# Perceiver layer: cross-attention, self-attention and a gated expert feed-forward

A Trainium2 kernel in raw Bass, and a series of changes to it. Each change is traced through the code, then its result is given.

With `NB` = 4, `SB` = 4, `NC` = 16 and `STEPS` = 32, TensorE, the scalar engine and the vector engine walk 128 cross-attention steps, two per loop iteration, with the items of `G.products` among and just after them, and then the self-attention and expert items of `G.rest`; GPSIMD takes one step per iteration. Context chunks and the `wk` and `wv` weights after `PRE` pass through the four slots of `M.stage` in the order of `G.staged`; SP loads a slot after `part_free` has confirmed that the item four places earlier is finished. The scalar engine's `split_hi` copies each item's high part. For context chunks the vector engine (even) or GPSIMD (odd) then subtracts to get the remainder in `ctxT[:, 1]`, and GPSIMD waits on `whi_done` before it handles a weight. TensorE forms keys, scores, transposes and weighted values from these, and explicit semaphores such as `filled`, `chi_done`, `clo_even`, `whi_done`, `k_psum` and `t_psum` order all engines.

## The inputs

The reference program's inputs, by name, type and shape:

~~~text
x: float32 [4, 128, 512]
ctx_1024: float32 [4, 2048, 512]
L0_xattn_Wq: float32 [512, 1024]
L0_xattn_bq: float32 [1024]
L0_xattn_Wk: float32 [512, 1024]
L0_xattn_bk: float32 [1024]
L0_xattn_Wv: float32 [512, 1024]
L0_xattn_bv: float32 [1024]
L0_xattn_Wo: float32 [1024, 512]
L0_xattn_bo: float32 [512]
L0_attn_head_mask: float32 [16]
L0_attn_qkv_w: float32 [1536, 512]
L0_attn_qkv_b: float32 [1536]
L0_attn_fc_w: float32 [512, 512]
L0_attn_fc_b: float32 [512]
L0_ffn_sim_matrix: float32 [512, 16]
L0_ffn_gates: float32 [16]
L0_ffn_q_proj: float32 [16, 512, 128]
L0_ffn_k_proj: float32 [16, 512, 128]
L0_ffn_v_proj: float32 [16, 512, 128]
L0_ffn_o_proj: float32 [16, 128, 512]
~~~

## The kernel

This version passes the check below. Parts that the changes do not touch are left out, as marked.

~~~python
import math
from collections import deque, namedtuple
from contextlib import ExitStack
import concourse.bass as bass
from concourse import mybir
F32 = mybir.dt.float32
F32R = mybir.dt.float32r
I32 = mybir.dt.int32
ALU = mybir.AluOpType
ACT = mybir.ActivationFunctionType
AX = mybir.AxisListType
P = 128
BANK = 512
EPS = 1e-5
STAGE_SLOTS = 4
class Shapes:
    def __init__(self, x, ctx, gates):
        self.NB, self.TQ, self.D = x.shape
        self.S = ctx.shape[1] * P
        self.C = self.D // P
        self.E = gates.shape[0]
        self.H, self.HD = 16, 64
        self.HW = self.H * self.HD
        self.NP = self.H // 2
        self.SB = self.S // BANK
        self.NC = self.S // P
        self.HALF = self.NP // 2
LN_STEPS = ("stats_done", "mv_done", "var_done", "std_done", "rstd_done", "xn_done")
def make_identity(nc, pool, ident, sem):
    nc.gpsimd.memset(ident[:], 0.0).then_inc(sem, 1)
    pool.wait_ge(sem, 1)
    nc.gpsimd.affine_select(out=ident[:], in_=ident[:], compare_op=ALU.not_equal, fill=1.0, base=0,
                            pattern=[[-1, P]], channel_multiplier=1).then_inc(sem, 1)
class Shared:
    def __init__(self, ctx, nc, Z):
        sb = lambda name, shape, dt=F32: ctx.enter_context(nc.sbuf_tensor(name, shape, dt))
        self.ident = sb("ident", [P, P])
        self.x2 = sb("x2", [P, Z.NB * Z.D])
        self.wv_at = nc.sbuf_base
        self.wv = sb("wv", [P, 2, Z.C, BANK], F32R)
        self.wk = sb("wk", [P, 2, 2, Z.C, P], F32R)
        self.stage = sb("stage", [P, STAGE_SLOTS, Z.D])
        self.gate = sb("gate", [P, 4, Z.E])
        self.stats, self.mv = sb("stats", [P, Z.NB * 6]), sb("mv", [P, Z.NB * 2])
def weight_parts(Z, M, item, raw):
    if item[0] == "wk":
        return raw.rearrange("p (k n) -> p k n", k=Z.C), M.wk[:, item[1] % 2, 0], M.wk[:, item[1] % 2, 1]
    return raw, M.wv[:, 0, item[2]], M.wv[:, 1, item[2]]
SELF_HD = 32
SELF_ORDER = (0, 1, 3, 2)
NEG = -3e38
NORM_EPS = 1e-12
EG = 4
Cross = namedtuple("Cross", "xs k_psum pv_done v_psum stats_done chunk_lo")
NO_BANK = ("ln", "lr", "gate", "gc", "const", "cs", "sr", "wt", "ee", "en")
TAIL_STEPS = {108: "lr0", 110: "lr1", 112: "lr2", 114: "lr3", 116: "lr4", 118: "gate ln0", 120: "sx0", 122: "ln1", 124:
              "sx1", 126: "ln2", 128: "sx2", 131: "sk0", 133: "sq0 tq0", 134: "sv0 sq1 const tk0", 135: "sk1"}
TAIL = """sl00 sl01 sl02 tk1 sr00 sr01 sv1 tq1 sp00 sl03 sr02 sx3 sp01 sl10 sq3 sr03 sr10 sp02 sl11 sk3 sp03 sp10 tq3 tk3 cs sw0 sv3 sl12
# ... lines 59 to 61 left out
def items_of(names):
    items = []
    for name in names.split():
        kind = name.rstrip("0123456789")
        items.append((kind,) + tuple(int(d) for d in name[len(kind):]))
    return items
class Plan:
    LAG_EXP, LAG_TURN, LAG_WEIGH = 5, 6, 8
    def __init__(self, Z):
        NB, NC, NP, SB, C = Z.NB, Z.NC, Z.NP, Z.SB, Z.C
        self.STEPS = NP * SB
        self.TOTAL = NB * self.STEPS
        self.LAST = self.TOTAL + 7
        self.HALVES = 2 * NB
        half = self.STEPS // 2
        self.products = {t: [] for t in range(self.LAST + 1)}
        for h in range(1, self.HALVES):
            for n in range(NC):
                self.products[half * h + (4 if n < 5 else 6 if n < 11 else 8)].append(("v", h, n))
        self.outs = []
        for b in range(NB):
            at = b * self.STEPS
            groups = [(at + 25, 0, 4), (at + 40, 4, 8)]
            if b == NB - 1:
# ... lines 86 to 88 left out
        for t, names in TAIL_STEPS.items():
            self.products[t] = items_of(names) + self.products[t] if t == self.LAST else self.products[t] + items_of(names)
        self.outs = [x for t in self.products for x in self.products[t] if x[0] == "o"]
        self.rest = items_of(TAIL)
        self.rest += self.experts()
        self.first = []
        for j, chunks in enumerate(((0, 1, 2), (3, 4), (5,), (6, 7), (8,), (9, 10), (11,), (12, 13), (14,), (15,))):
            self.first += [("v", 0, n) for n in chunks]
            if j == 0:
                self.first.append(("x",))
# ... lines 99 to 103 left out
        def place(x):
            if x[0] in NO_BANK or x in self.bank:
                return
            for y in [x[:2] + (r,) for r in range(4)] if x[0] == "sl" else [x]:
                place_one(y)
        at = {x: n for n, x in enumerate(self.rest)}
        def place_one(x):
            if x in at:
                banks.remove(soonest := min(banks, key=lambda bank: at.get(last[bank], -1)))
                banks.appendleft(soonest)
            bank = banks.popleft()
            banks.append(bank)
            self.bank[x], self.earlier[x], last[bank] = bank, last.get(bank), x
            counts[x[0]] = counts.get(x[0], 0) + 1
            self.nth[x] = counts[x[0]]
        for x in self.first:
            if x[0] == "v":
                place(x)
        for t in range(self.LAST + 1):
            if t % 2 == 0:
                for x in [("k", t), ("k", t + 1)] * (t < self.TOTAL) + self.products[t] + self.products[t + 1]:
                    place(x)
        banks.extend((3, 4, 5, 6, 7))
        last.update({3: ("t", 0), 4: ("t", 1), 5: ("t", 0), 6: ("t", 1), 7: ("a",)})
        for x in self.rest:
            place(x)
        units = [x for t in self.products for x in self.products[t] if x[0] == "sl"] + [x for x in self.rest if x[0] == "sl"]
        self.unit = {x[1:]: n for n, x in enumerate(units)}
        self.rank = {b: n for n, b in enumerate(SELF_ORDER)}
        self.y_last = {x[1]: self.nth[x] for x in self.rest if x[0] == "y"}
        outs = [x for x in self.rest if x[0] == "eo"]
        self.last_out = {x[2]: n for n, x in enumerate(outs)}
        self.same_rows = {x: [z for z in outs[:n] if z[2] == x[2]][-1] for n, x in enumerate(outs) if any(z[2] == x[2] for z in outs[:n])}
        work = [(2 - self.STEPS, ("ctx", 0, n)) for n in range(NC)]
        work += [(SB * i - 3, ("wk", i)) for i in range(2, NB * NP)]
        work += [(half * h - 6 + c, ("wv", h, c)) for h in range(1, self.HALVES) for c in range(C)]
        work += [(self.STEPS * b + (-3 if n < 6 else -2 if n < 9 else -1 if n < 12 else 0), ("ctx", b, n))
                 for b in range(1, NB) for n in range(NC)]
        work += [(self.TOTAL - 3 + n // 2, ("ctx", NB, n)) for n in range(NC)]
        work.sort(key=lambda w: (w[0], ("ctx", "wk", "wv").index(w[1][0]), w[1]))
        self.staged = [x for _, x in work]
        self.slot = {x: n % STAGE_SLOTS for n, x in enumerate(self.staged)}
        self.filled = {x: 16 * (n // STAGE_SLOTS + 1) for n, x in enumerate(self.staged)}
        self.weight_count, self.splits = {}, {t: [] for t in range(self.LAST + 1)}
        for t, x in work:
            if x[0] != "ctx":
                self.weight_count[x] = len(self.weight_count) + 1
            if t >= 0:
                self.splits[t].append(x)
        self.LAST_WEIGHT = len(self.weight_count)
        loads = [(work[max(n - STAGE_SLOTS, 0)][0], 0, n, x) for n, x in enumerate(self.staged)]
        loads += [(SB * i - 3, 1, i, ("q", i)) for i in range(2, NB * NP)]
        loads += [(half * k + (9 if k % 2 == 0 else 10), 2, k, ("wo", k)) for k in range(1, 2 * NB)]
        self.loads = [x for *_, x in sorted(loads[NC:])]
    def group(self, n):
        return SELF_ORDER[2 * n:2 * n + 2]
    def experts(self):
        rest = []
        follow = {(4, 0): [("wt", 7)], (5, 0): [("wt", 8)], (6, 0): [("wt", 9)], (7, 0): [("wt", 10)], (8, 0): [("wt", 11)],
                  (8, 1): [("eq", 0), ("eq", 1)], (8, 3): [("es",)], (9, 0): [("wt", 12)], (9, 1): [("ee",)], (9, 3): [("en",)],
                  (10, 0): [("wt", 13)], (10, 1): [("ep",)], (11, 0): [("wt", 14)],
                  (11, 1): [("ea", SELF_ORDER[0])], (11, 2): [("ea", SELF_ORDER[1])], (11, 3): [("ea", SELF_ORDER[2])]}
        for m in range(4, 12):
            for n, b in enumerate(SELF_ORDER):
                rest += [("y", m, b)] + follow.get((m, n), [])
        outs = [("eo", m, b, e) for m in range(12, 16) for pair in (SELF_ORDER[:2], SELF_ORDER[2:]) for e in range(EG) for b in pair]
        for n, x in enumerate(outs):
            rest += [x] + [("ea", SELF_ORDER[3])] * (n == 1) + [("wt", 15)] * (n == 2)
        return rest
PRE = [("wv", 0, c) for c in range(4)] + [("wk", 0), ("wk", 1)]
class Tail:
    KINDS = ("sx", "sq", "sk", "sv", "tq", "tk", "sl", "sp", "sw", "sf", "sh", "sim", "gl", "y", "eq", "es", "ep", "ea", "eo")
    def __init__(self, ctx, nc, Z, M, G, ps, W, kst_at, prob_at, wo_at, pT_at, v_at):
        self.nc, self.Z, self.M, self.G, self.ps, self.W = nc, Z, M, G, ps, W
        NB, C, D, E = Z.NB, Z.C, Z.D, Z.E
        KB = 1024
        at = lambda name, shape, where, dt=F32: nc.alloc_sbuf_tensor_at("t_" + name, shape, dt, offset=where)
        sb = lambda name, shape, dt=F32: ctx.enter_context(nc.sbuf_tensor("t_" + name, shape, dt))
        sem = lambda name: ctx.enter_context(nc.semaphore("t_" + name))
        self.H, self.HD, self.R = 16, SELF_HD, P // SELF_HD
        H, HD, R = self.H, self.HD, self.R
# ... lines 185 to 207 left out
        def part(name, shape, dt=F32):
            where, small[0] = small[0], small[0] + -(-4 * math.prod(shape[1:]) // 32) * 32
            return at(name, shape, where, dt)
# ... lines 211 to 243 left out
    BY_POOL = (0, 1, 2, 13, 14, 15)
    def weight(self, m):
        block = slice(m % 4 * BANK, (m % 4 + 1) * BANK)
        return self.W[:, 0, :, block], self.W[:, 1, :, block]
    def weight_ready(self, eng, m):
        eng.wait_ge(self.whi_done, m + 1)
        if m in self.BY_POOL:
            eng.wait_ge(self.wlo_pool, self.BY_POOL.index(m) + 1)
        else:
            eng.wait_ge(self.wlo_dve, len([n for n in range(m) if n not in self.BY_POOL]) + 1)
    def tokens(self, b):
        return slice(b * P, (b + 1) * P)
    def bank(self, item):
        return self.ps[:, self.G.bank[item]]
    def sync(self, sp, X, projections, fc_b, qkv_b, out):
        G, NB = self.G, self.Z.NB
        sp.wait_ge(X.k_psum, G.TOTAL)
        for n in range(3):
            sp.dma_start(self.bias[:, n], qkv_b[n:n + 1].broadcast_to([P, self.Z.D])).then_inc(self.bias_in, 16)
        sp.dma_start(self.bias[:, 3], fc_b.rearrange("(a d) -> a d", a=1).broadcast_to([P, self.Z.D])).then_inc(self.bias_in, 16)
        sp.wait_ge(X.pv_done, 2 * G.TOTAL)
        for m in range(16):
            if m >= 3:
# ... lines 267 to 273 left out
    def pool_begin(self, pool, head_mask, head_maskT, gates):
        pool.dma_start(self.hm_b[:], head_mask.rearrange("(a d) -> a d", a=1).broadcast_to([P, self.H])).then_inc(self.hm_in, 16)
        pool.dma_start(self.hmT[:], head_maskT).then_inc(self.hm_in, 16)
        pool.dma_start(self.M.gate[:, 0], gates.rearrange("(a e) -> a e", a=1).broadcast_to([P, self.Z.E])).then_inc(self.gate_in, 16)
    def pool(self, pool, X, item, sim_matrix):
# ... lines 279 to 299 left out
        elif kind == "const":
            pool.wait_ge(X.pv_done, 2 * G.TOTAL)
            pool.dma_start(self.sm[:], sim_matrix.rearrange("(c p) e -> p c e", p=P)).then_inc(self.sim_in, 16)
            nc.gpsimd.memset(self.ones[:], 1.0).then_inc(self.const_done, 1)
# ... lines 304 to 314 left out
    def tensor(self, pe, X, item, bank_free):
# ... lines 316 to 318 left out
        C, R, HD, W, E = Z.C, self.R, self.HD, self.W, Z.E
# ... lines 320 to 326 left out
        def passes(out, a, w, terms):
            for n, (i, j, c) in enumerate(terms):
                mm = nc.tensor.matmul(out, a(i, c), w(j, c), start=n == 0, stop=n == len(terms) - 1)
            return mm
        def turn(parts):
            for n, part in enumerate(parts):
                mm = nc.tensor.transpose(ps[:, n * P:(n + 1) * P], part, ident[:])
            return mm
# ... lines 335 to 423 left out
    def logits(self, pe, b, bank_free):
        G, R, HD = self.G, self.R, self.HD
# ... lines 426 to 437 left out
    def scalar(self, act, X, item):
        nc, G, Z, kind = self.nc, self.G, self.Z, item[0]
        C, R = Z.C, self.R
        nth = G.nth.get(item, 0)
        if kind == "sx":
            b = item[1]
            act.wait_ge(self.psum[kind], nth)
            if nth == 1:
                act.wait_ge(X.v_psum, Z.NC * G.HALVES)
            nc.scalar.copy(self.xT[:, 0, :, self.tokens(b)], self.bank(item).rearrange("p (c t) -> p c t", c=C)).then_inc(self.xhi_done, 1)
        elif kind == "tk":
# ... lines 449 to 503 left out
    def step(self, dve, ins):
        self.steps += 1
        ins.then_inc(self.chain, 1)
        dve.wait_ge(self.chain, self.steps)
    def root(self, dve, x, y, part):
        V, E = self.nc.vector, x.shape[-1]
        bits, near, minus = self.bits[:, :E], self.near[:, :E], self.minus[:, :E]
        if part == 0:
            V.tensor_scalar(minus, x, -0.5, None, ALU.mult)
            self.step(dve, V.tensor_scalar(bits, x.bitcast(I32), 1, None, ALU.logical_shift_right))
            self.step(dve, V.tensor_scalar(y.bitcast(I32), bits, -1, 0x5F3759DF, ALU.mult, ALU.add))
        else:
            self.step(dve, V.tensor_tensor(near, y, y, ALU.mult))
            self.step(dve, V.tensor_tensor(near, near, minus, ALU.mult))
            self.step(dve, V.scalar_tensor_tensor(y, near, 1.5, y, ALU.add, ALU.mult))
    def vector(self, dve, X, item):
        nc, G, Z, M, kind = self.nc, self.G, self.Z, self.M, item[0]
        V, C, R, E, NB = nc.vector, Z.C, self.R, Z.E, Z.NB
# ... lines 522 to 534 left out
        elif kind == "lr":
            rows = slice(0, NB - 1)
            if item[1] == 0:
# ... lines 538 to 541 left out
                self.step(dve, V.tensor_scalar(self.var[:, rows], mv[:, rows, 1], EPS, None, ALU.add))
            else:
                self.root(dve, self.var[:, rows], self.rstd[:, rows], item[1] - 1)
        elif kind == "sx":
# ... lines 546 to 676 left out
    def gating(self, dve, item):
        V, NB, E, G = self.nc.vector, self.Z.NB, self.Z.E, self.G
# ... lines 679 to 726 left out
    def gating_end(self, dve, item):
        V = self.nc.vector
        ranks = slice(2 * item[1], 2 * item[1] + 2)
        g = lambda n: self.g[:, n, ranks]
        g1 = lambda n: self.g1[:, n, ranks]
        step = lambda ins: self.step(dve, ins)
        wide = lambda a: a[:, :, None].broadcast_to([P, 2, self.Z.E])
        dve.wait_ge(self.gexp_done, item[1] + 1)
        step(V.tensor_tensor(g(14), g(11), g(13), ALU.mult))
        step(V.tensor_reduce(g1(6), g(14), AX.X, ALU.add))
        step(V.reciprocal(g1(7), g1(6)))
        V.tensor_tensor(self.rw[:, ranks], g(14), wide(g1(7)), ALU.mult).then_inc(self.rw_done, 1)
    def use_product(self, dve, item):
        V, G, NB = self.nc.vector, self.G, self.Z.NB
# ... lines 741 to 748 left out
        for j in range(EG):
            e = eg * EG + j
            y, w = ps[:, j * P:(j + 1) * P], self.rw[:, k, e:e + 1]
            if eg == 0:
                ins = V.tensor_scalar(acc[:, b, j], y, w, None, ALU.mult)
            else:
                ins = V.scalar_tensor_tensor(acc[:, b, j], y, w, acc[:, b, j], ALU.mult, ALU.add)
            ins.then_inc(self.out["y"], 1)
# ... lines 757 to 762 left out
def layer(nc, Z, M, x, ctx_in, Wq, bq, Wk, bk, Wv, bv, Wo, bo, q_s, self_w, qkv_b, fc_b, head_mask, head_maskT, gates,
          sim_matrix, projections, out):
    NB, C, NP, S, SB, NC, D, HD, HALF, HW = Z.NB, Z.C, Z.NP, Z.S, Z.SB, Z.NC, Z.D, Z.HD, Z.HALF, Z.HW
    TOK = NB * P
    SCALE = HD ** -0.5
    ROUNDS = 2 * SB
    G = Plan(Z)
    TOTAL, LAST, STEPS = G.TOTAL, G.LAST, G.STEPS
    SCB, TB, OB = 3, 5, 7
    QBUFS = 2
    SLOTS = 6
    with ExitStack() as ctx:
        sb = lambda name, shape, dt=F32: ctx.enter_context(nc.sbuf_tensor("b_" + name, shape, dt))
        at = lambda name, shape, where, dt=F32: nc.alloc_sbuf_tensor_at("b_" + name, shape, dt, offset=where)
        sem = lambda name: ctx.enter_context(nc.semaphore("b_" + name))
        ps = ctx.enter_context(nc.psum_tensor("b_ps", [P, 8, BANK], F32))
# ... lines 779 to 782 left out
        V = sb("V", [P, NC, BANK])
# ... lines 784 to 835 left out
        def chunk_lo(eng, b, n):
            eng.wait_ge(clo_even, NC // 2 * b + n // 2 + 1)
            if n > 0:
                eng.wait_ge(clo_odd, NC // 2 * b + (n + 1) // 2)
        def outs_of(k):
            return [n for n, (_, b, first, _) in enumerate(G.outs) if 2 * b + first // HALF == k]
        def half_bank(t, half):
            return SCB + 2 * (t % 2) + half
        def weight_lo(eng, item):
            if item in PRE:
                eng.wait_ge(pre_lo, PRE.index(item) + 1)
            else:
                eng.wait_ge(wlo_done, G.weight_count[item])
        X = Cross(xs=xs, k_psum=k_psum, pv_done=pv_done, v_psum=v_psum, stats_done=stats_done, chunk_lo=chunk_lo)
        def part_free(eng, item):
            kind = item[0]
            if kind == "ctx":
                eng.wait_ge((clo_even, clo_odd)[item[2] % 2], NC // 2 * item[1] + item[2] // 2 + 1)
            else:
                eng.wait_ge(wlo_done, G.weight_count[item])
        @block.sync
        def _(sp):
            def load(item):
                n = G.staged.index(item)
                if n >= STAGE_SLOTS:
                    part_free(sp, G.staged[n - STAGE_SLOTS])
                slot = G.slot[item]
                src = {"ctx": lambda: ctx_in[item[1], item[2]] if item[1] < NB else self_w[item[2]], "wk": lambda: Wk[item[1] % NP],
                       "wv": lambda: Wv[item[1] % 2, :, item[2] * BANK:(item[2] + 1) * BANK]}[item[0]]()
                sp.dma_start(M.stage[:, slot], src).then_inc(filled[slot], 16)
            def load_q(i):
                b, j = divmod(i, NP)
                if b == 0:
                    sp.wait_ge(q_stored[j % QBUFS], 32 * (j // QBUFS + 1))
                if i >= 2:
                    sp.wait_ge(s_psum, 2 * SB * (i - 1))
                sp.dma_start(q[:, i % 2].bitcast(F32), q_s[:, j, :, b * P:(b + 1) * P].rearrange("l d t -> d l t")
                             ).then_inc(q_in[i % 2], 16)
# ... lines 874 to 883 left out
            for i in range(2):
                sp.dma_start(raw[C + i], Wk[i]).then_inc(pre_in[C + i], 16)
            for n in range(4, NC):
                load(("ctx", 0, n))
            sp.dma_start(bkT[:], bk.rearrange("(j p) -> p j", p=P), allow_slow_non_contiguous=True).then_inc(bias_in, 16)
# ... lines 889 to 893 left out
            for item in G.loads:
                if item[0] == "q":
                    load_q(item[1])
                elif item[0] == "wo":
                    k = item[1]
                    sp.wait_ge(o_psum, outs_of(k - 1)[-1] + 1)
                    sp.dma_start(wo[:], Wo[:, k % 2 * HALF:(k % 2 + 1) * HALF]).then_inc(wo_in, 16)
                else:
                    load(item)
            tail.sync(sp, X, projections, fc_b, qkv_b, out)
        @block.gpsimd
        def _(pool):
# ... lines 906 to 908 left out
            tail.pool_begin(pool, head_mask, head_maskT, gates)
            def chunk_rest(b, n):
                pool.wait_ge(chi_done, NC * b + n + 1)
                raw_chunk = M.stage[:, G.slot["ctx", b, n]].rearrange("p (c t) -> p c t", c=C)
                nc.gpsimd.tensor_tensor(ctxT[:, 1, :, n * P:(n + 1) * P], raw_chunk,
                                        ctxT[:, 0, :, n * P:(n + 1) * P].bitcast(F32), ALU.subtract).then_inc(clo_odd, 1)
            chunk_rest(0, 1)
            chunk_rest(0, 3)
            for j in range(NP):
                if 2 * j + 5 < NC:
                    chunk_rest(0, 2 * j + 5)
                pool.wait_ge(qlo_done, j + 1)
                for l, src in enumerate((qhi, qlo)):
# ... lines 922 to 926 left out
            for t in range(LAST + 1):
                for item in G.splits[t]:
                    if item[0] == "ctx":
                        if item[2] % 2:
                            chunk_rest(item[1], item[2])
                    else:
                        pool.wait_ge(whi_done, G.weight_count[item])
                        source, hi, lo = weight_parts(Z, M, item, M.stage[:, G.slot[item]])
# ... lines 935 to 942 left out
        def _(pe):
            def bank_free(item):
# ... lines 945 to 950 left out
                elif kind == "v":
                    pe.wait_ge(v_out, NC * old[1] + old[2] + 1)
                elif kind == "o":
                    pe.wait_ge(o_out, G.outs.index(old) + 1)
                elif kind == "t":
                    pe.wait_ge((te_done, to_done)[old[1]], TOTAL)
                elif kind == "a":
                    pe.wait_ge(o_free, NB * NP)
                else:
                    pe.wait_ge(tail.out[kind], G.nth[old] * (EG if kind == "y" else 1))
            def value_chunk(item):
                _, h, n = item
# ... lines 963 to 972 left out
            def out_product(item):
                _, b, first, last = item
                bank_free(item)
                pe.wait_ge(wo_in, 16 * (2 * b + first // HALF + 1))
                pe.wait_ge(attn_done, NP * b + last)
                for i in range(first, last):
                    mm = nc.tensor.matmul(ps[:, G.bank[item]], attnT[:, i], wo[:, i % HALF], start=i == first, stop=i == last - 1)
                mm.then_inc(o_psum, 1)
            def keys(t):
                b, s, i = t // STEPS, t % SB, t // SB
                bank_free(("k", t))
                if t % STEPS < SB:
                    chunk_lo(pe, b, SB * s + SB - 1)
                if s == 0:
                    weight_lo(pe, ("wk", i))
                terms = [(a, w, k) for a, w in ((0, 0), (1, 0), (0, 1)) for k in range(C)]
                for m, (a, w, k) in enumerate(terms):
                    mm = nc.tensor.matmul(ps[:, G.bank["k", t]], wk[:, i % 2, w, k], ctxT[:, a, k, s * BANK:(s + 1) * BANK],
                                          start=m == 0, stop=m == len(terms) - 1)
                mm.then_inc(k_psum, 1)
# ... lines 993 to 1010 left out
            def transpose_probs(w):
                i, s = divmod(w, SB)
                for half in range(2):
                    pe.wait_ge(exp_done, 2 * w + 2)
                    pe.wait_ge(s_out, min(2 * (w + G.LAG_TURN - 1) + half + 1, 2 * TOTAL))
                    if w >= 2:
                        pe.wait_ge((te_done, to_done)[half], w - 1)
                    for m in range(4):
                        c, h = 4 * s + 2 * half + m // 2, m % 2
                        mm = nc.tensor.transpose(ps[:, half_bank(w, half), m * P:(m + 1) * P], prob[:, i % 2, h, c * P:(c + 1) * P], ident[:])
                    mm.then_inc(t_psum, 1)
            def weigh(w):
                i, s = divmod(w, SB)
                for half in range(2):
# ... lines 1025 to 1031 left out
                    pe.wait_ge((te_done, to_done)[half], w + 1)
                    pe.wait_ge(v_out, NC * (i // HALF) + 4 * s + 2 * half + 2)
                    for m in range(4):
                        c, h = 4 * s + 2 * half + m // 2, m % 2
                        col = (i % HALF * 2 + h) * HD
                        mm = nc.tensor.matmul(ps[h * HD:(h + 1) * HD, OB, 0:P], V[:, c, col:col + HD], pT[:, (2 * w + half) % SLOTS, m],
                                              start=c == 0, stop=c == NC - 1)
                    mm.then_inc(pv_done, 1)
            pe.wait_ge(id_ready, 2)
            for item in G.first:
                if item[0] == "v":
                    value_chunk(item)
                elif item[0] == "x":
                    for b in range(NB):
# ... lines 1046 to 1050 left out
                        mm.then_inc(xT_psum, 1)
                else:
                    j = item[1]
                    if j == 0:
# ... lines 1055 to 1063 left out
            for t in range(0, LAST + 1, 2):
                w = t - G.LAG_TURN
                if t < TOTAL:
                    keys(t)
                    keys(t + 1)
                if 1 <= t <= TOTAL:
                    scores(t - 1)
                if t < TOTAL:
                    scores(t)
                if 0 <= w < TOTAL:
                    transpose_probs(w)
                if w >= 2:
                    weigh(w - 2)
                    weigh(w - 1)
                if 0 <= w < TOTAL:
                    transpose_probs(w + 1)
                for item in G.products[t] + G.products[t + 1]:
                    if item[0] == "v":
                        value_chunk(item)
                    elif item[0] == "o":
                        out_product(item)
                    else:
                        tail.tensor(pe, X, item, bank_free)
            for item in G.rest:
                tail.tensor(pe, X, item, bank_free)
        @block.scalar
        def _(act):
            def split_hi(item):
                slot = G.slot[item]
                act.wait_ge(filled[slot], G.filled[item])
                if item[0] == "ctx":
                    _, b, n = item
                    if b > 0:
                        act.wait_ge(k_psum, STEPS * b - SB + n // SB + 1)
                        act.wait_ge(v_psum, NC * (2 * b - 1) + n + 1)
                    nc.scalar.copy(ctxT[:, 0, :, n * P:(n + 1) * P], M.stage[:, slot].rearrange("p (c t) -> p c t", c=C)
                                   ).then_inc(chi_done, 1)
                    return
                if item[0] == "wk":
                    act.wait_ge(k_psum, SB * (item[1] - 1))
                else:
                    act.wait_ge(v_psum, NC * item[1])
                source, hi, _ = weight_parts(Z, M, item, M.stage[:, slot])
                nc.scalar.copy(hi, source).then_inc(whi_done, 1)
            def pre_split(n):
                act.wait_ge(pre_in[n], 16)
                source, hi, _ = weight_parts(Z, M, PRE[n], raw[n])
                nc.scalar.copy(hi, source).then_inc(pre_hi, 1)
            for n in range(C):
                pre_split(n)
            for n in range(3):
                split_hi(("ctx", 0, n))
            act.wait_ge(ln[2], 1)
            nc.scalar.activation(std[:], var[:], ACT.Sqrt).then_inc(ln[3], 1)
            split_hi(("ctx", 0, 3))
            act.wait_ge(bq_in, 16)
            for item in G.first:
                if item[0] == "x":
                    for n in range(C, len(PRE)):
                        pre_split(n)
                elif item[0] == "v" and item[2] + 4 < NC:
                    split_hi(("ctx", 0, item[2] + 4))
                elif item[0] == "q":
                    j = item[1]
                    act.wait_ge(q_psum, j + 1)
                    if j >= QBUFS:
                        act.wait_ge(q_stored[j % QBUFS], 32 * (j // QBUFS))
                    nc.scalar.activation(qhi[:, j % QBUFS], ps[:, SCB + j % 2, :TOK], ACT.Identity, bias=bqT[:, j:j + 1]
                                         ).then_inc(qhi_done, 1)
            act.wait_ge(bias_in, 32)
            for i in range(QBUFS):
                act.wait_ge(q_stored[i], 32 * (NP // QBUFS))
            def keys_hi(t):
                i = t // SB
                act.wait_ge(k_psum, t + 1)
                if t >= 2:
                    act.wait_ge(s_psum, 2 * (t - 1))
                nc.scalar.activation(kst[:, t % 2, 0], ps[:, G.bank["k", t]], ACT.Identity,
                                     bias=bkT[:, i % NP:i % NP + 1]).then_inc(khi_done, 1)
            def exponentials(e):
                i, s = divmod(e, SB)
                if s == 0:
                    act.wait_ge(negm_done, i + 1)
                    if i >= 2:
                        act.wait_ge(rinv_done, i - 1)
                for h in range(2):
                    p = prob[:, i % 2, h, s * BANK:(s + 1) * BANK]
                    nc.scalar.activation(p, p, ACT.Exp, bias=negm[:, i % 2, h:h + 1], scale=SCALE,
                                         accum_out=sums[:, i % 2, h, s:s + 1]).then_inc(exp_done, 1)
            def turned_even(w):
                act.wait_ge(t_psum, 2 * w + 1)
                if 2 * w >= SLOTS:
                    act.wait_ge(pv_done, 2 * w - SLOTS + 1)
                nc.scalar.copy(pT[:, 2 * w % SLOTS], ps[:, half_bank(w, 0)].rearrange("p (m t) -> p m t", m=4)).then_inc(te_done, 1)
            for t in range(0, LAST + 1, 2):
                w, e = t - G.LAG_TURN, t - G.LAG_EXP
                if t < TOTAL:
                    keys_hi(t)
                if 0 <= e < TOTAL:
                    exponentials(e)
                if t < TOTAL:
                    keys_hi(t + 1)
                if 0 <= w < TOTAL:
                    turned_even(w)
                for item in G.splits[t]:
                    split_hi(item)
                if 0 <= e + 1 < TOTAL:
                    exponentials(e + 1)
                for item in G.splits[t + 1]:
                    split_hi(item)
                if 0 <= w < TOTAL:
                    turned_even(w + 1)
                for item in G.products[t] + G.products[t + 1]:
                    tail.scalar(act, X, item)
            for item in G.rest:
                tail.scalar(act, X, item)
        @block.vector
        def _(dve):
            def chunk_rest(b, n):
                dve.wait_ge(chi_done, NC * b + n + 1)
                raw_chunk = M.stage[:, G.slot["ctx", b, n]].rearrange("p (c t) -> p c t", c=C)
                nc.vector.tensor_tensor(ctxT[:, 1, :, n * P:(n + 1) * P], raw_chunk,
                                        ctxT[:, 0, :, n * P:(n + 1) * P].bitcast(F32), ALU.subtract).then_inc(clo_even, 1)
            def pre_rest(n):
                dve.wait_ge(pre_hi, n + 1)
                source, hi, lo = weight_parts(Z, M, PRE[n], raw[n])
                nc.vector.tensor_tensor(lo, source, hi.bitcast(F32), ALU.subtract).then_inc(pre_lo, 1)
            def value_out(item):
                _, h, n = item
                dve.wait_ge(v_psum, NC * h + n + 1)
                if h > 0:
                    dve.wait_ge(pv_done, (HALF * h - 1) * ROUNDS + n // 2 + 1)
                nc.vector.tensor_copy(V[:, n], ps[:, G.bank[item]]).then_inc(v_out, 1)
            def residual(item):
                _, b, first, last = item
                at = G.outs.index(item)
                dve.wait_ge(o_psum, at + 1)
                if at > 0:
                    dve.wait_ge(o_out, at)
                nc.vector.tensor_tensor(xs[:, b], ps[:, G.bank[item]], xs[:, b], ALU.add).then_inc(o_out, 1)
                if last == NP:
                    dve.wait_ge(o_out, at + 1)
                    nc.vector.bn_stats(M.stats[:, b * 6:(b + 1) * 6], xs[:, b]).then_inc(stats_done, 1)
                    if b == NB - 1:
                        tail.vector(dve, X, ("ln", b))
            for n in range(C):
                pre_rest(n)
            chunk_rest(0, 0)
            for b in range(NB):
                dve.wait_ge(x_in[b], 16)
# ... lines 1214 to 1218 left out
            nc.vector.tensor_scalar(var[:], mv[:, :, 1], EPS, None, ALU.add).then_inc(ln[2], 1)
            chunk_rest(0, 2)
            dve.wait_ge(ln[3], 1)
            nc.vector.reciprocal(rstd[:], std[:]).then_inc(ln[4], 1)
# ... lines 1223 to 1227 left out
            for item in G.first:
                if item[0] == "v":
                    value_out(item)
                    if item[2] + 4 < NC and item[2] % 2 == 0:
                        chunk_rest(0, item[2] + 4)
                elif item[0] == "x":
                    for b in range(NB):
# ... lines 1235 to 1237 left out
                    for n in range(C, len(PRE)):
                        pre_rest(n)
                else:
                    j = item[1]
                    dve.wait_ge(qhi_done, j + 1)
# ... lines 1243 to 1247 left out
            def keys_lo(t):
                i = t // SB
                dve.wait_ge(khi_done, t + 1)
                nc.vector.scalar_tensor_tensor(kst[:, t % 2, 1], ps[:, G.bank["k", t]],
                                               bkT[:, i % NP:i % NP + 1], kst[:, t % 2, 0].bitcast(F32),
                                               ALU.add, ALU.subtract).then_inc(klo_done, 1)
            def scores_out(e):
                i, s = divmod(e, SB)
                dve.wait_ge(s_psum, 2 * (e + 1))
                if i >= 2:
                    dve.wait_ge(t_psum, ROUNDS * (i - 2) + 2 * (s + 1))
                for h in range(2):
                    nc.vector.tensor_scalar(prob[:, i % 2, h, s * BANK:(s + 1) * BANK], ps[:, half_bank(e + 1, h)], 1.0, None,
                                            ALU.mult, ALU.max, accum_out=mx[:, i % 2, h, s:s + 1]).then_inc(s_out, 1)
                if s == SB - 1:
                    dve.wait_ge(s_out, 2 * (e + 1))
                    nc.vector.tensor_reduce(mt[:], mx[:, i % 2], AX.X, ALU.max).then_inc(mt_done, 1)
                    dve.wait_ge(mt_done, i + 1)
                    nc.vector.tensor_scalar(negm[:, i % 2], mt[:], -SCALE, None, ALU.mult).then_inc(negm_done, 1)
                    dve.wait_ge(negm_done, i + 1)
            def turned_odd(w):
                i, s = divmod(w, SB)
                dve.wait_ge(t_psum, 2 * w + 2)
                if 2 * w >= SLOTS:
                    dve.wait_ge(pv_done, 2 * w - SLOTS + 2)
                nc.vector.tensor_copy(pT[:, (2 * w + 1) % SLOTS], ps[:, half_bank(w, 1)].rearrange("p (m t) -> p m t", m=4)).then_inc(to_done, 1)
                if s == SB - 1:
                    dve.wait_ge(exp_done, 2 * SB * (i + 1))
                    nc.vector.tensor_reduce(total[:], sums[:, i % 2], AX.X, ALU.add).then_inc(total_done, 1)
                    dve.wait_ge(total_done, i + 1)
                    if i >= 2:
                        dve.wait_ge(pv_done, ROUNDS * (i - 1))
                    nc.vector.reciprocal(rinv[:, i % 2], total[:]).then_inc(rinv_done, 1)
                    dve.wait_ge(rinv_done, i + 1)
            def attention_out(i):
                dve.wait_ge(pv_done, ROUNDS * (i + 1))
                if i > 0:
                    dve.wait_ge(attn_done, i)
                nc.vector.tensor_copy(rb[:], ps[:, OB, P:2 * P]).then_inc(rb_done, 1)
                dve.wait_ge(rb_done, i + 1)
                nc.vector.tensor_tensor(scaled[:], ps[:, OB, 0:P], rb[:], ALU.mult).then_inc(o_free, 1)
                dve.wait_ge(o_free, i + 1)
                if i == 0:
                    dve.wait_ge(xbo_done, NB)
                if i >= NP and i % HALF == 0:
                    old = [n for n, x in enumerate(G.outs) if x[1] == i // NP - 1 and x[3] <= i % NP + HALF]
                    dve.wait_ge(o_psum, old[-1] + 1)
                nc.vector.tensor_scalar(attnT[:, i % NP], scaled[:], bvT[:, i % NP:i % NP + 1], None, ALU.add
                                        ).then_inc(attn_done, 1)
            for t in range(0, LAST + 1, 2):
                w = t - G.LAG_TURN
                chunks = [[item for item in G.splits[n] if item[0] == "ctx" and item[2] % 2 == 0] for n in (t, t + 1)]
                if t < TOTAL:
                    keys_lo(t)
                if 1 <= t <= TOTAL:
                    scores_out(t - 1)
                if t < TOTAL:
                    scores_out(t)
                if 0 <= w < TOTAL:
                    turned_odd(w)
                if t < TOTAL:
                    keys_lo(t + 1)
                for item in chunks[0] + chunks[1]:
                    chunk_rest(item[1], item[2])
                if 0 <= w < TOTAL:
                    turned_odd(w + 1)
                if w > 0 and w % SB == 0:
                    attention_out(w // SB - 1)
                for item in G.products[t] + G.products[t + 1]:
                    if item[0] == "v":
                        value_out(item)
                    elif item[0] == "o":
                        residual(item)
                    else:
                        tail.vector(dve, X, item)
            for item in G.rest:
                tail.vector(dve, X, item)
def laid_out(inputs):
    import numpy as np
    a = {name: np.asarray(value) for name, value in inputs.items()}
    x, ctx = a["x"], a["ctx_1024"]
    NB, _, D = x.shape
    S, C = ctx.shape[1], D // P
    HW = a["L0_xattn_Wq"].shape[1]
    E = a["L0_ffn_gates"].shape[0]
    qkv = a["L0_attn_qkv_w"].reshape(16, 3, D // 16, D)
    self_w = [qkv[:, t].reshape(D, D) for t in range(3)] + [a["L0_attn_fc_w"]]
    proj = [a[f"L0_ffn_{n}_proj"] for n in "qkv"]
    out = {
        "x": x,
        "ctx": ctx.reshape(NB, S // P, P, C, P).transpose(0, 1, 4, 3, 2).reshape(NB, S // P, P, D),
        "Wq": a["L0_xattn_Wq"].reshape(C, P, HW).transpose(1, 0, 2),
        "Wk": a["L0_xattn_Wk"].reshape(C, P, HW // P, P).transpose(2, 1, 0, 3).reshape(HW // P, P, C * P),
        "Wv": a["L0_xattn_Wv"].reshape(C, P, HW // BANK, BANK).transpose(2, 1, 0, 3).reshape(HW // BANK, P, C * BANK),
        "Wo": a["L0_xattn_Wo"].reshape(HW // P, P, D).transpose(1, 0, 2),
        "bq": a["L0_xattn_bq"], "bk": a["L0_xattn_bk"], "bv": a["L0_xattn_bv"], "bo": a["L0_xattn_bo"],
        "head_mask": a["L0_attn_head_mask"],
        "head_maskT": np.repeat(a["L0_attn_head_mask"].reshape(4, 4).T, 32, axis=0),
        "self_w": np.concatenate([w.T.reshape(C, P, 4, P).transpose(2, 1, 0, 3).reshape(4, P, D) for w in self_w]),
# ... lines 1347 to 1353 left out
def perceiver_layer(nc, out, x, ctx, Wq, bq, Wk, bk, Wv, bv, Wo, bo, head_mask, head_maskT, self_w, qkv_b, fc_b,
                    sim_matrix, gates, q_proj, k_proj, v_proj, o_proj):
    Z = Shapes(x, ctx, gates)
    scratch = lambda name, shape: nc.dram_tensor(name, shape, F32, kind="Internal").ap()
    q_s = scratch("q_s", [2, Z.NP, P, Z.NB * P])
    projections = (q_proj, k_proj, v_proj, o_proj)
    with ExitStack() as outer:
        M = Shared(outer, nc, Z)
        layer(nc, Z, M, x, ctx, Wq, bq, Wk, bk, Wv, bv, Wo, bo, q_s, self_w, qkv_b, fc_b, head_mask, head_maskT, gates,
              sim_matrix, projections, out)
def kernel(**inputs):
    import concourse.bacc as bacc
    from concourse.bass_utils import run_bass_kernel_spmd
    nc = bacc.Bacc("TRN2", target_bir_lowering=False, num_devices=1)
    arrays, args = {}, {}
    for name, a in laid_out(inputs).items():
        arrays[f"in_{name}"] = a
        args[name] = nc.dram_tensor(f"in_{name}", a.shape, mybir.dt.from_np(a.dtype), kind="ExternalInput").ap()
    out = nc.dram_tensor("out", inputs["x"].shape, F32, kind="ExternalOutput").ap()
    perceiver_layer(nc, out, **args)
    r = run_bass_kernel_spmd(nc, [arrays], core_ids=[0])
    return r.results[0]["out"]
~~~

## The check

Each version is built for the chip and then run in the instruction-level simulator with its race detector on. The run must end, and the outputs must be finite and agree with the reference within bounds. A version can fail by a data race (a PSUM bank conflict among them), a semaphore race, a deadlock, NaN or inf, wrong values, a read of memory that it has not written, or a refusal by the build. The simulator fills memory that was never written with NaN and refuses most reads of bytes that still belong to an earlier tile.

## Change 1, to the kernel above

~~~diff
--- before.py
+++ after.py
@@ -137,7 +137,7 @@
         work = [(2 - self.STEPS, ("ctx", 0, n)) for n in range(NC)]
         work += [(SB * i - 3, ("wk", i)) for i in range(2, NB * NP)]
         work += [(half * h - 6 + c, ("wv", h, c)) for h in range(1, self.HALVES) for c in range(C)]
-        work += [(self.STEPS * b + (-3 if n < 6 else -2 if n < 9 else -1 if n < 12 else 0), ("ctx", b, n))
+        work += [(self.STEPS * b + (-3 if n < 4 else -2 if n < 7 else -1 if n < 12 else 0), ("ctx", b, n))
                  for b in range(1, NB) for n in range(NC)]
         work += [(self.TOTAL - 3 + n // 2, ("ctx", NB, n)) for n in range(NC)]
         work.sort(key=lambda w: (w[0], ("ctx", "wk", "wv").index(w[1][0]), w[1]))
@@ -1169,10 +1169,10 @@
                     split_hi(item)
                 if 0 <= e + 1 < TOTAL:
                     exponentials(e + 1)
+                if 0 <= w < TOTAL:
+                    turned_even(w + 1)
                 for item in G.splits[t + 1]:
                     split_hi(item)
-                if 0 <= w < TOTAL:
-                    turned_even(w + 1)
                 for item in G.products[t] + G.products[t + 1]:
                     tail.scalar(act, X, item)
             for item in G.rest:
@@ -1307,10 +1307,12 @@
                     turned_odd(w)
                 if t < TOTAL:
                     keys_lo(t + 1)
-                for item in chunks[0] + chunks[1]:
+                for item in chunks[0]:
                     chunk_rest(item[1], item[2])
                 if 0 <= w < TOTAL:
                     turned_odd(w + 1)
+                for item in chunks[1]:
+                    chunk_rest(item[1], item[2])
                 if w > 0 and w % SB == 0:
                     attention_out(w // SB - 1)
                 for item in G.products[t] + G.products[t + 1]:
~~~

Some context chunks move to later steps in work, and both split_hi over G.splits[t + 1] and chunk_rest over chunks[1] now follow turned_even(w + 1) and turned_odd(w + 1). Two things are to be checked: whether every chunk that keys awaits through chunk_lo can finish before that wait blocks the needed t_psum, and whether split_hi overwrites ctxT only after its earlier readers finish.

Chunks 0–3 of batch b now have step 32b − 3, chunks 4–6 step 32b − 2, 7–11 step 32b − 1 and 12–15 step 32b. `keys` asks for chunks 3 and 7 in iteration 32b, and for 11 and 15 in iteration 32b + 2. Chunks 0–11 are handled by iteration 32b − 2 and 12–15 in iteration 32b, always at least one iteration earlier. The moved loops wait behind `turned_even(w + 1)` and `turned_odd(w + 1)`, whose `t_psum` comes from `transpose_probs(w + 1)` of the same iteration. TensorE issues it before the next iteration's `keys`, and its `exp_done` and `s_out` come from calls ahead of the moved loops. A chunk's load awaits an item of an earlier loop, or (b, 7) for (b, 11), which GPSIMD subtracts once it is split. No circle forms.

`split_hi` carries its own waits. `k_psum` at 32b − 4 + n // 4 + 1 covers the previous batch's last `keys` on that block, and `v_psum` at 16(2b − 1) + n + 1 its last value product. The Trainium skill's page "TensorE: Matmul & The Clock Gate" states that matmuls complete in program order, so earlier readers are covered too. `chunk_rest` follows through `chi_done`, once per even chunk.

Verdict: it passes the check.

Result: the version passed the check.

## Change 2, on top of change 1

~~~diff
--- before.py
+++ after.py
@@ -137,9 +137,7 @@
         work = [(2 - self.STEPS, ("ctx", 0, n)) for n in range(NC)]
         work += [(SB * i - 3, ("wk", i)) for i in range(2, NB * NP)]
         work += [(half * h - 6 + c, ("wv", h, c)) for h in range(1, self.HALVES) for c in range(C)]
-        work += [(self.STEPS * b + (-3 if n < 4 else -2 if n < 7 else -1 if n < 12 else 0), ("ctx", b, n))
-                 for b in range(1, NB) for n in range(NC)]
-        work += [(self.TOTAL - 3 + n // 2, ("ctx", NB, n)) for n in range(NC)]
+        work += [(self.STEPS * b - 3 + n // 4 + n % 4 // 2, ("ctx", b, n)) for b in range(1, NB + 1) for n in range(NC)]
         work.sort(key=lambda w: (w[0], ("ctx", "wk", "wv").index(w[1][0]), w[1]))
         self.staged = [x for _, x in work]
         self.slot = {x: n % STAGE_SLOTS for n, x in enumerate(self.staged)}
@@ -1157,22 +1155,26 @@
                 nc.scalar.copy(pT[:, 2 * w % SLOTS], ps[:, half_bank(w, 0)].rearrange("p (m t) -> p m t", m=4)).then_inc(te_done, 1)
             for t in range(0, LAST + 1, 2):
                 w, e = t - G.LAG_TURN, t - G.LAG_EXP
+                chunks = [[item for item in G.splits[n] if item[0] == "ctx"] for n in (t, t + 1)]
                 if t < TOTAL:
                     keys_hi(t)
                 if 0 <= e < TOTAL:
                     exponentials(e)
+                for item in chunks[0]:
+                    split_hi(item)
                 if t < TOTAL:
                     keys_hi(t + 1)
                 if 0 <= w < TOTAL:
                     turned_even(w)
-                for item in G.splits[t]:
-                    split_hi(item)
                 if 0 <= e + 1 < TOTAL:
                     exponentials(e + 1)
+                for item in chunks[1]:
+                    split_hi(item)
                 if 0 <= w < TOTAL:
                     turned_even(w + 1)
-                for item in G.splits[t + 1]:
-                    split_hi(item)
+                for item in G.splits[t] + G.splits[t + 1]:
+                    if item[0] != "ctx":
+                        split_hi(item)
                 for item in G.products[t] + G.products[t + 1]:
                     tail.scalar(act, X, item)
             for item in G.rest:
@@ -1299,6 +1301,8 @@
                 chunks = [[item for item in G.splits[n] if item[0] == "ctx" and item[2] % 2 == 0] for n in (t, t + 1)]
                 if t < TOTAL:
                     keys_lo(t)
+                for item in chunks[0]:
+                    chunk_rest(item[1], item[2])
                 if 1 <= t <= TOTAL:
                     scores_out(t - 1)
                 if t < TOTAL:
@@ -1307,12 +1311,10 @@
                     turned_odd(w)
                 if t < TOTAL:
                     keys_lo(t + 1)
-                for item in chunks[0]:
+                for item in chunks[1]:
                     chunk_rest(item[1], item[2])
                 if 0 <= w < TOTAL:
                     turned_odd(w + 1)
-                for item in chunks[1]:
-                    chunk_rest(item[1], item[2])
                 if w > 0 and w % SB == 0:
                     attention_out(w // SB - 1)
                 for item in G.products[t] + G.products[t + 1]:
~~~

Context chunks get one step formula for batches 1 to 4, the scalar engine splits chunks earlier and weights after turned_even(w + 1), and the vector engine's chunk_rest loops move earlier. Two things are to be checked: whether chunk_rest over chunks[0] can get its chi_done without the scores_out behind it, and whether no chunk's M.stage load awaits, through part_free, a weight split later on the scalar engine.

In batch 1 chunks 0–1 have step 29, 2–5 step 30, 6–9 step 31, 10–13 step 32 and 14–15 step 33. At t = 30 the vector engine waits for `chi_done` 19 and 21. `keys_lo(30)` has already seen `khi_done` 31, so `k_psum` is 31, while `split_hi` asks for 29 or 30. After `keys_hi(30)` only `exponentials(25)` stands ahead of it. With t even, e is odd, so `s == 0` never holds there and no `negm_done` is awaited. At t = 32 the request is 31 or 32 against 33. The `v_psum` counts asked for come from value products of iteration 24 and before. `scores_out(t - 1)` supplies none of it.

Items 28 to 36 are wv(2, 2), (1, 0), (1, 1), wk 8, wv(2, 3), (1, 2) to (1, 5). Each load awaits the item four places back. Chunks 0–1 await wk 7 and wv(2, 0), split in iterations 24 and 26. Chunks 2–5 of iteration 30 await (1, 0), (1, 1), wk 8 and wv(2, 3), all split in iteration 28. From chunk 6 on, the item awaited is chunk n − 4, subtracted earlier. Batches 2 and 3 repeat this 32 and 64 steps later; batch 4 starts at 125, after the last weight at 121. `keys` needs chunks 3 and 7 in iteration 32 and 11 and 15 in iteration 34; chunks 0–9 are handled by iteration 30 and 10–15 in iteration 32.

Verdict: it passes the check.

Result: the version passed the check.

## Change 3, on top of change 1

~~~diff
--- before.py
+++ after.py
@@ -137,7 +137,7 @@
         work = [(2 - self.STEPS, ("ctx", 0, n)) for n in range(NC)]
         work += [(SB * i - 3, ("wk", i)) for i in range(2, NB * NP)]
         work += [(half * h - 6 + c, ("wv", h, c)) for h in range(1, self.HALVES) for c in range(C)]
-        work += [(self.STEPS * b + (-3 if n < 4 else -2 if n < 7 else -1 if n < 12 else 0), ("ctx", b, n))
+        work += [(self.STEPS * b + (-3 if n < 6 else -2 if n < 9 else -1 if n < 12 else 0), ("ctx", b, n))
                  for b in range(1, NB) for n in range(NC)]
         work += [(self.TOTAL - 3 + n // 2, ("ctx", NB, n)) for n in range(NC)]
         work.sort(key=lambda w: (w[0], ("ctx", "wk", "wv").index(w[1][0]), w[1]))
@@ -1161,18 +1161,21 @@
                     keys_hi(t)
                 if 0 <= e < TOTAL:
                     exponentials(e)
+                for item in G.splits[t]:
+                    split_hi(item)
                 if t < TOTAL:
                     keys_hi(t + 1)
                 if 0 <= w < TOTAL:
                     turned_even(w)
-                for item in G.splits[t]:
-                    split_hi(item)
                 if 0 <= e + 1 < TOTAL:
                     exponentials(e + 1)
+                for item in G.splits[t + 1]:
+                    split_hi(item)
                 if 0 <= w < TOTAL:
                     turned_even(w + 1)
-                for item in G.splits[t + 1]:
-                    split_hi(item)
+                for item in G.splits[t] + G.splits[t + 1]:
+                    if item[0] != "ctx":
+                        split_hi(item)
                 for item in G.products[t] + G.products[t + 1]:
                     tail.scalar(act, X, item)
             for item in G.rest:
@@ -1299,6 +1302,8 @@
                 chunks = [[item for item in G.splits[n] if item[0] == "ctx" and item[2] % 2 == 0] for n in (t, t + 1)]
                 if t < TOTAL:
                     keys_lo(t)
+                for item in chunks[0]:
+                    chunk_rest(item[1], item[2])
                 if 1 <= t <= TOTAL:
                     scores_out(t - 1)
                 if t < TOTAL:
@@ -1307,12 +1312,10 @@
                     turned_odd(w)
                 if t < TOTAL:
                     keys_lo(t + 1)
-                for item in chunks[0]:
+                for item in chunks[1]:
                     chunk_rest(item[1], item[2])
                 if 0 <= w < TOTAL:
                     turned_odd(w + 1)
-                for item in chunks[1]:
-                    chunk_rest(item[1], item[2])
                 if w > 0 and w % SB == 0:
                     attention_out(w // SB - 1)
                 for item in G.products[t] + G.products[t + 1]:
~~~

The earlier chunk steps return, the scalar engine's split_hi loops move earlier with a non-ctx loop added after turned_even(w + 1), and the vector engine's chunk_rest loops move earlier. Two things are to be checked: whether chunk_rest over chunks[0] can get its chi_done before scores_out(t - 1), and whether whi_done rises once per weight, from an M.stage slot still holding that weight.

At t = 30, `chunks[0]` holds (1, 6) and (1, 8), which wait for `chi_done` 23 and 25. `keys_lo(30)` has already seen `khi_done` 31, so `k_psum` is 31, and `split_hi` asks for 30 or 31. `exponentials(25)` ahead of it has no `negm_done` wait, since 25 % 4 is 1. The loads await (1, 4) and `("wk", 8)`, both handled in iteration 28. `scores_out(29)` is not needed, and each even chunk is subtracted once.

The loops over `G.splits[t]` and `G.splits[t + 1]` still include weights, so the added loop splits each weight again. The first is `("wk", 2)` at step 5, in iteration t = 4. There w is −2, so no `turned_even` separates the two calls. Both copies write `wk[:, 0, 0]` after waiting for `filled[0]` 80 and `k_psum` 4. The second finds both already met, and no wait in `split_hi` names `whi_done`, so the second write is unordered against the first: a data race.

`whi_done` also reaches 2 after one weight, releasing GPSIMD's wait for `("wk", 3)` too soon; that needs the second copy completed, so it comes later.

Verdict: it fails with a data race.

Result: the version failed with a data race.

~~~text
RaceCondition: Single-core race (core 0)
WRITE(wk) without proper synchronization with prior op WRITE(wk) which is Activation instruction #40, but this WRITE is only synchronized with Activation instructions through #36.
Prior Instruction I-11196 : ACT TensorCopy wait:S[b_k_psum]>=4 out=[dt.float32r@wk_set:[[2048, 128], [1, 512]]] in=[dt.float32@stage_set:[[2048, 128], [1, 512]]]  update:S[b_whi_done]++1
Current Instruction I-11199 : ACT TensorCopy wait:S[b_k_psum]>=4 out=[dt.float32r@wk_set:[[2048, 128], [1, 512]]] in=[dt.float32@stage_set:[[2048, 128], [1, 512]]]  update:S[b_whi_done]++1
~~~
